# A change to a kernel

A Trainium2 kernel in raw Bass. Each change is traced through the code before it is run; then its result is given, and at the end why.

## The inputs

From the reference program:

~~~python
kernel_name = 'mk_seq_postln_d1_jaxref_r8_6734e9'
~~~

The reference program's inputs, by name, type and shape:

~~~text
L0_attn_x: float32 [8, 256, 128]
L0_attn_Wq: float32 [128, 128]
L0_attn_bq: float32 [128]
L0_attn_Wk: float32 [128, 8]
L0_attn_bk: float32 [8]
L0_attn_Wv: float32 [128, 8]
L0_attn_bv: float32 [8]
L0_attn_Wo: float32 [128, 128]
L0_attn_bo: float32 [128]
L0_ffn_g1: float32 [128]
L0_ffn_g2: float32 [128]
L0_ffn_wq: float32 [128, 1024]
L0_ffn_wk: float32 [128, 256]
L0_ffn_wv: float32 [128, 256]
L0_ffn_wo: float32 [1024, 128]
L0_ffn_router_w: float32 [128, 8]
L0_ffn_router_b: float32 [8]
L0_ffn_w1: float32 [8, 128, 256]
L0_ffn_w2: float32 [8, 128, 256]
L0_ffn_w3: float32 [8, 256, 128]
~~~

## The kernel

This version passes the check below. Parts that the changes do not touch are left out, as marked.

~~~python
from contextlib import ExitStack
import numpy as np
import concourse.bass as bass
from concourse import mybir
F32 = mybir.dt.float32
F32R = mybir.dt.float32r
BF16 = mybir.dt.bfloat16
ALU = mybir.AluOpType
ACT = mybir.ActivationFunctionType
AX = mybir.AxisListType
P = 128
NB, T, C = 8, 256, 128
NT = T // P
NTILES = NB * NT
H = 16
DA = C // H
DB = 64
HKV = 4
G = H // HKV
E, HID = 8, 256
# ... lines 21 to 35 left out
QA = DA * (H + 1)
# ... lines 37 to 60 left out
class Ring:
    def __init__(self, banks):
        self.banks, self.at = banks, {}
# ... lines 64 to 75 left out
        self.at[step, name] = len(self.at)
    def bank(self, step, name):
        return self.at[step, name] % self.banks
    def full(self, step, name):
# ... lines 80 to 83 left out
def consts():
# ... lines 85 to 87 left out
    fa = freq(DA, DA // 2)
# ... lines 89 to 94 left out
    sb = np.concatenate([-np.sin(ang), np.sin(ang)], -1)
# ... lines 96 to 100 left out
    full_tiles = np.tile(P * np.arange(4, dtype=np.float32), (P, 1))
    before = np.tile(np.tri(E, k=-1, dtype=np.float32).reshape(1, -1), (P, 1))
    places = np.tile(np.arange(sum(COUNT), dtype=np.float32), (P, 1))
    f = np.concatenate([np.eye(P), rot, iota + 1, E - iota, np.ones((P, P)), spare, full_tiles, before, places], 1) \
        .astype(np.float32)
    add_row = np.eye(P)
    add_row[0] = 1.0
    by_query = np.where(p[None, :] > p[:, None], NEG, 0.0)
    by_key = by_query.T.copy()
    top_row = np.zeros((P, P))
    top_row[0] = 1.0
    b = np.concatenate([np.eye(P), add_row, by_query, by_key, np.ones((P, P)), tri, top_row], 1)
    return f, b.astype(np.float32).astype(np.dtype("bfloat16"))
ROT = NT * DA * 2 + NT * DB * 2
CF_ID, CF_ROT, CF_IOTA, CF_DOWN, CF_ONES = 0, P, P + ROT, P + ROT + E, P + ROT + 2 * E
CF_SPARE = CF_ONES + P
CF_FULL = CF_SPARE + NTILES
CF_BEFORE, CF_PLACES = CF_FULL + 4, CF_FULL + 4 + E * E
# ... lines 119 to 132 stand in the diff
    with ExitStack() as ctx:
        inv_dram = nc.dram_tensor("inv_dram", (2 * H, P), F32, kind="Internal").ap()
        xs_dram = nc.dram_tensor("xs_dram", (ROWS + NB * T, C), F32, kind="Internal").ap()
        ys_dram = [nc.dram_tensor(f"ys_dram{i}", (P * n + 1, C), F32, kind="Internal").ap()
                   for i, n in enumerate(COUNT)]
        def rows(dram, lo, hi):
            return dram[P * lo:P * hi, :].rearrange("(t p) c -> p t c", p=P)
        def sb(name, shape, dt=F32):
            return ctx.enter_context(nc.sbuf_tensor(name, shape, dt))
        def psum(name, shape):
            return ctx.enter_context(nc.psum_tensor(name, shape, F32))
        def sem(name):
            return ctx.enter_context(nc.semaphore(name))
        ps_st = psum("ps_st", [P, 2, 2, 512])
        ps_r = psum("ps_r", [P, RING.banks, 512])
        cft = sb("cft", [P, CF])
        cbt = sb("cbt", [P, CB], BF16)
        ident = cft[:, CF_ID:CF_ID + P]
        ones_f = cft[:, CF_ONES:CF_ONES + P]
        rot_a = cft[:, CF_ROT:CF_ROT + 2 * NT * DA].rearrange("p (k t d) -> p k t d", k=2, t=NT)
        rot_b = cft[:, CF_ROT + 2 * NT * DA:CF_ROT + ROT].rearrange("p (k t d) -> p k t d", k=2, t=NT)
        tri = cbt[:, CB_TRI:CB_TRI + P]
        iota = cft[:, CF_IOTA:CF_IOTA + E]
        down = cft[:, CF_DOWN:CF_DOWN + E]
        spare = cft[:, CF_SPARE:CF_SPARE + NTILES]
        full_tiles = cft[:, CF_FULL:CF_FULL + 4]
        before = cft[:, CF_BEFORE:CF_BEFORE + E * E].rearrange("p (e f) -> p e f", e=E)
        places = cft[:, CF_PLACES:CF_PLACES + sum(COUNT)]
        ident_b = cbt[:, CB_ID:CB_ID + P]
        add_row = cbt[:, CB_ADD:CB_ADD + P]
        qmask = cbt[:, CB_QMASK:CB_QMASK + P]
# ... lines 164 to 179 stand in the diff
        xf_all = x_all
        kq_a = sb("kq_a", [P, E * HID], F32R)
        qta = kq_a[:, 0:4 * T].rearrange("p (b t) -> p b t", b=4)
        kta = kq_a[:, 4 * T:].rearrange("p (a t) -> p a t", a=4)
        lg_all = sb("lg_all", [P, NTILES, E])
        xT_a = sb("xT_a", [P, T])
        xT_b = sb("xT_b", [P, T])
        qbuf = [sb(f"qbuf{u}", [P, H * T], F32R) for u in range(2)]
        qhi = [b[:, 0:H // 2 * T].rearrange("p (j t) -> p j t", j=H // 2) for b in qbuf]
        qlo = [b[:, H // 2 * T:].rearrange("p (j t) -> p j t", j=H // 2) for b in qbuf]
        kbuf = [sb(f"kbuf{u}", [P, 4 * T + HKV // 2 * T], F32R) for u in range(2)]
        kdiag = [b[:, 0:4 * T].rearrange("p (j b t) -> p j b t", j=HKV // 2, b=2) for b in kbuf]
        klo = [b[:, 4 * T:].rearrange("p (j t) -> p j t", j=HKV // 2) for b in kbuf]
        pt = sb("pt", [P, 4, H, P])
        nrow = sb("nrow", [P, H, T], BF16)
        negmax = sb("negmax", [2 * H, P], BF16)
        nega = [sb(f"nega{t}", [H, P], F32R) for t in range(NT)]
# ... lines 197 to 202 stand in the diff
        qkr_a = sb("qkr_a", [P, NT, QA + DA])
        pvs = sb("pvs", [P, NT, 512])
        oTa = sb("oTa", [P, NT * C])
        y_a = sb("y_a", [P, NT, C])
        rda = sb("rda", [P, NT, H])
        va = [sb(f"va{u}", [P, NT, RG]) for u in range(2)]
        vb = [sb(f"vb{u}", [P, NT, HKV, DB]) for u in range(2)]
        pvb = [sb(f"pvb{u}", [P, HKV // 2, NT, 512]) for u in range(2)]
        smb = sb("smb", [P, NT, 512])
        flat2 = sb("flat2", [P, E * HID])
        flat0, flat1 = (b[:, :, :, :].rearrange("p a b c -> p (a b c)") for b in pvb)
        qz = flat2[:, 0:NT * H * RG].rearrange("p (t h r) -> p t h r", t=NT, h=H)
        oa_tok = flat2[:, NT * H * RG:NT * H * RG + NT * C].rearrange("p (t h d) -> p t h d", t=NT, h=H)
        prod_a = flat2[:, NT * (H * RG + C):NT * (H * RG + C + 2 * QA)].rearrange("p (i t k) -> p i t k", i=2, t=NT)
        w12_flat = pt[:, 2:4].rearrange("p a h t -> p (a h t)")
        w12 = w12_flat.rearrange("p (e w n) -> p e w n", e=E, w=2)
        w3_flat = flat0[:, 0:E * HID // P * C]
        w3s = flat0[:, 0:E * HID // P * C].rearrange("p (e k c) -> p e k c", e=E, k=HID // P)
        zeros = flat1[:, 0:4 * C]
        flat_q = qkr[:, :, :].rearrange("p t n -> p (t n)")
# ... lines 223 to 227 left out
        yg = [flat_p[i][:, 0:(hi - lo) * C].rearrange("p (t c) -> p t c", c=C) for i, (lo, hi) in enumerate(PASSES)]
# ... lines 229 to 260 left out
        ended = late[:, 928:928 + COUNT[0] * E]
        held, first, last = (late[:, 1096 + E * i:1096 + E * (i + 1)] for i in range(3))
        ahead = late[:, 1120:1120 + COUNT[0]]
        fits, score = (late[:, at:at + 2 * NTILES].rearrange("p (k t) -> p k t", k=2) for at in (736, 1220))
        inv_t = sb("inv_t", [P, 512 // RG])
        wy, wx = (late[:, at:at + NTILES] for at in (768, 784))
        fmv = late[:, 1140:1140 + 2 * NTILES].rearrange("p (t k) -> p t k", k=2)
        froot = late[:, 1172:1172 + 3 * NTILES].rearrange("p (k t) -> p k t", k=3)
        carrier = sb("carrier", [P, 1])
        map_in, share_in, keep_in = sem("map_in"), sem("share_in"), sem("keep_in")
        ch_in = sem("ch_in")
        oh_in, e_in, chain_r = sem("oh_in"), sem("e_in"), sem("chain_r")
        up_full = sem("up_full")
        a_in = sem("a_in")
        prod_e = sem("prod_e")
        hid_in = sem("hid_in")
        zx_in, z_dma, sc_in, sc_dma = sem("zx_in"), sem("z_dma"), sem("sc_in"), sem("sc_dma")
        xe_in = [[sem(f"xe_in{i}{k}") for k in range(len(CHUNKS_X[i]))] for i in range(2)]
        ys_dma = [sem("ys_dma0"), sem("ys_dma1")]
# ... lines 280 to 286 stand in the diff
        x0_in, x_in = sem("x0_in"), sem("x_in")
        prep = sem("prep")
        zeroed = sem("zeroed")
        full = sem("full")
        free = [sem(f"free{b}") for b in range(RING.banks)]
        sc_a, sc_b = sem("sc_a"), sem("sc_b")
        probs_a, probs_b = sem("probs_a"), sem("probs_b")
        xn_in = sem("xn_in")
        prod_in = sem("prod_in")
        rot_in = sem("rot_in")
        add_in = sem("add_in")
        v_in = sem("v_in")
        hi_in = sem("hi_in")
        kz_in = sem("kz_in")
        chain_k = sem("chain_k")
        chain_o = sem("chain_o")
        r_dma = [sem("r_dma0"), sem("r_dma1")]
        n_dma = sem("n_dma")
        s_dma = sem("s_dma")
# ... lines 306 to 320 left out
        def pt_a(kind):
            return pt[:, 2 + kind % 2]
        def counted(part):
            lo, hi = PARTS[part]
            return ps_r[:, RING.bank(NB - (part == 0), f"cnt{part}"), 0:2 * (hi - lo) * E] \
                .rearrange("p (k t e) -> p k t e", k=2, t=hi - lo)
        def ranked(i):
            lo, hi = PASSES[i]
            return ps_r[:, RING.bank(NB - 1 + i, f"rk{i}"), 0:(hi - lo + 1) * E].rearrange("p (t e) -> p t e", e=E)
        def emptied(eng, s, name):
            eng.wait_ge(free[RING.bank(s, name)], RING.freed(s, name) + 1)
        def filled(eng, s, name):
            eng.wait_ge(full, RING.full(s, name))
            return RING.bank(s, name)
        block = ctx.enter_context(nc.Block())
        @block.sync
        def _(sp):
            nc.sync.dma_start(cft[:, 0:CF_FIRST], cf[:, 0:CF_FIRST]).then_inc(w_in, 16)
            nc.sync.dma_start(wa[:, 0:C], Wq).then_inc(w_in, 16)
# ... lines 340 to 349 stand in the diff
            sp.wait_ge(wb_in, WB_IN)
            sp.wait_ge(zx_in, 1)
            nc.sync.dma_start(xs_dram[0:ROWS, :].rearrange("(e p j) c -> p e (j c)", e=E, p=P),
                              zeros.unsqueeze(1).broadcast_to([P, E, 4 * C])).then_inc(z_dma, 16)
            for i in range(2):
                nc.sync.dma_start(ys_dram[i][P * COUNT[i]:, :], zeros[0:1, 0:C]).then_inc(z_dma, 16)
            def divisors(s):
                sp.wait_ge(inv_sb, s)
                nc.sync.dma_start(inv_dram, sums[:, :]).then_inc(i_dma, 16)
                sp.wait_ge(i_dma, 16 * s)
                for b in range(2):
                    nc.sync.dma_start(oT[DB * b:DB * (b + 1)].rearrange("p k t g c -> p (k t g c)"),
                                      inv_dram[H * b:H * (b + 1), :].rearrange("(o h) c -> o (h c)", o=1)
                                      .broadcast_to([DB, H * P])) \
                        .then_inc(b_dma, 16)
            def row_of_max_a(s, t):
                emptied(sp, s, f"nm{t}")
                rows = qta[NROW::RG, :, P * t:P * (t + 1)]
                nc.sync.dma_start(rows.bitcast(F32), nega[t][:, :].bitcast(F32)).then_inc(r_dma[t], 16)
            for s in range(FIRST, NB):
                on = stages(s)
                if s + AHEAD["TA"] == NB:
                    sp.wait_ge(x1_in, NB)
                    for i, w in enumerate((w1, w2)):
# ... lines 374 to 378 left out
                if "SB" in on and s < NB - 1:
                    emptied(sp, s, "sm1")
                    for b in range(2):
                        nc.sync.dma_start(sums[H * b:H * (b + 1), :], smb[RG * b::DB].rearrange("p t c -> p (t c)")) \
# ... lines 383 to 385 left out
                if "MB" in on:
                    emptied(sp, s, "nmT")
                    for t in range(NT):
                        nc.sync.dma_start(nrow[0:1, :, P * t:P * (t + 1)],
                                          negmax[H * t:H * (t + 1), :]).then_inc(n_dma, 16)
            sp.wait_ge(oT_in, 1 + NB - 1)
            nc.sync.dma_start(w3s, w3.rearrange("e (k p) c -> p e k c", p=P)).then_inc(w3_in, 16)
            sp.wait_ge(sc_dma, 16 * (PASSES[0][1] - PASSES[0][0]))
            for k, (lo, hi) in enumerate(CHUNKS_X[0]):
                nc.sync.dma_start(xe[0][:, lo:hi, :], rows(xs_dram, lo, hi)).then_inc(xe_in[0][k], 16)
            for n, (i, g) in enumerate(GROUPS):
                emptied(sp, NB, f"dn{n}")
                nc.sync.dma_start(rows(ys_dram[i], g[0] - START[i], g[-1] + 1 - START[i]), ysb[:, n % 2, 0:len(g), :]) \
                    .then_inc(ys_dma[n % 2], 16)
            for i, (lo, hi) in enumerate(FINAL):
                sp.wait_ge(fin_in, i + 1)
                nc.sync.dma_start(out.rearrange("b (t p) c -> p (b t) c", p=P)[:, lo:hi, :],
                                  z_all[:, lo:hi, :]).then_inc(out_dma, 16)
# ... lines 404 to 419 stand in the diff
            ins.then_inc(prep, 1)
            pool.wait_ge(c_in, C_IN)
            nc.gpsimd.tensor_copy(nrow[:, :, :].rearrange("p h (t c) -> p (h t) c", t=NT),
                                  kmask.unsqueeze(1).broadcast_to([P, H * NT, P])).then_inc(prep, 1)
            def spread_a(n):
                pool.wait_ge(chain_k, n + 1)
                both = qkr_a[:, :, 0:QA].rearrange("p t (h d) -> p t h d", d=DA)
                high = hr[:, :, :].bitcast(F32).rearrange("p t (h d) -> p t h d", d=DA)
                nc.gpsimd.tensor_tensor(qz[:, :, :, 2 * DA:3 * DA], both[:, :, 0:H, :], high[:, :, 0:H, :],
                                        ALU.subtract)
                for i in range(2):
                    nc.gpsimd.tensor_copy(qz[:, :, :, DA * i:DA * (i + 1)], high[:, :, 0:H, :])
                places = kz[:, :, :].rearrange("p t (a r) -> p t a r", a=4)
                one, hi_k = (x[:, :, H:, :].broadcast_to([P, NT, 4, DA]) for x in (both, high))
                for i in (0, 2):
                    nc.gpsimd.tensor_copy(places[:, :, :, DA * i:DA * (i + 1)], hi_k)
                nc.gpsimd.tensor_tensor(places[:, :, :, DA:2 * DA], one, hi_k, ALU.subtract).then_inc(kz_in, 1)
            def add_rotary(s, t):
                for i in range(3):
                    emptied(pool, s, f"p{t}{i}")
                    w = 512 if i < 2 else HKV * DB
                    part = qkr[:, t, 512 * i:512 * i + w]
# ... lines 442 to 448 left out
            def keep_inputs(lo, hi, src):
                for k in range(lo, hi):
                    ins = nc.gpsimd.tensor_tensor(src[:, k - lo, :], src[:, k - lo, :],
                                                  wx[:, k:k + 1].broadcast_to([P, C]), ALU.mult)
# ... lines 453 to 456 left out
            for s in range(FIRST, NB):
# ... lines 458 to 469 left out
                if s == FIRST:
                    for z in range(2):
                        nc.gpsimd.memset(kdiag[z][:, :, :, :].bitcast(F32), 0.0).then_inc(zeroed, 1)
                    nc.gpsimd.memset(zeros, 0.0).then_inc(zx_in, 1)
                if "PB" in on:
                    pool.wait_ge(add_in, 6 * (s + 2) + 6)
                    if "SB" in on:
                        pool.wait_ge(full, RING.full(s, "sm1"))
                    nc.gpsimd.tensor_copy(vb[u][:, :, :, :].rearrange("p t k d -> p t (k d)"), qkr[:, :, QB:]) \
# ... lines 479 to 494 left out
            for k, (lo, hi) in enumerate(CHUNKS_X[1]):
                nc.gpsimd.dma_start(xe[1][:, lo - START[1]:hi - START[1], :], rows(xs_dram, lo, hi)) \
# ... lines 497 to 509 left out
        def _(pe):
            order = iter(RING.at)
            def fill(s, name):
                assert next(order) == (s, name)
                b, f = RING.bank(s, name), RING.freed(s, name)
                if f > 0:
                    pe.wait_ge(free[b], f)
                return ps_r[:, b, :]
            def mask_rows(s, name, i):
                o = fill(s, name)
                heads = 4 if i < 4 else 2
                o = o.rearrange("p (h k) -> p h k", h=heads)
                nc.tensor.matmul(o[:, :, P * (i >= 4):], ident_b, qmask.unsqueeze(1).broadcast_to([P, heads, P]),
                                 start=True, stop=False, skip_group_check=True)
                return o
            def turn_x(s, name, x):
                o = fill(s, name)
                for t in range(NT):
                    mm = nc.tensor.transpose(o[:, P * t:P * (t + 1)], x[:, t, :], ident)
# ... lines 529 to 534 stand in the diff
                    if t == 0:
# ... lines 536 to 542 stand in the diff
                kt, qt = BLOCKS[kind]
                if n or c:
                    pe.wait_ge(probs_a, E_A * n + 2 * c)
                if c == 0 and s >= 0:
                    pe.wait_ge(probs_b, E_B * (s + 1))
                pe.wait_ge(r_dma[qt], 16 * (n + 1))
                o = [ps_st[:, a // 2, a % 2, :].rearrange("p (h t) -> p h t", h=4) for a in range(4)]
                for a in range(4) if kind != OFF else ():
                    nc.tensor.matmul(o[a], ident_b, kmask.unsqueeze(1).broadcast_to([P, 4, P]), start=True, stop=False)
                for a in range(4):
                    rows = slice(RG * a, RG * a + NROW + 1)
                    mm = nc.tensor.matmul(o[a], kta[rows, a, P * kt:P * (kt + 1)], qta[rows, :, P * qt:P * (qt + 1)],
                                          start=kind == OFF, stop=True, tile_position=(RG * a, 0))
                    if a % 2:
                        mm.then_inc(sc_a, 1)
            def values_a(s, qt):
                n = s + AHEAD["SA"]
                o = fill(s, f"av{qt}")
                if qt == 0:
# ... lines 562 to 564 left out
                for i, (kind, kt) in enumerate(blocks):
                    for a in range(4):
                        mm = nc.tensor.matmul(o[RG * a:RG * (a + 1), :], va[n % 2][:, kt, :],
                                              pt_a(kind)[:, 4 * a:4 * a + 4, :], start=i == 0,
                                              stop=i == len(blocks) - 1, tile_position=(0, RG * a))
                mm.then_inc(full, 1)
            def turn_values(s):
                for t in range(NT):
                    o = fill(s, f"tv{t}")
                    if t == 0:
                        emptied(pe, s - 1, "av0")
                        emptied(pe, s - 1, "av1")
                    for b in range(4):
                        mm = nc.tensor.transpose(o[:, P * b:P * (b + 1)], pvs[:, t, P * b:P * (b + 1)], ident)
                    mm.then_inc(full, 1)
            def turn_out(s):
                for t in range(NT):
                    o = fill(s, f"ot{t}")
                    if t == 0:
                        emptied(pe, s, "tv0")
                        emptied(pe, s, "tv1")
                    nc.tensor.transpose(o[:, 0:P], oa_tok[:, t, :, :].rearrange("p h d -> p (h d)"), ident) \
                        .then_inc(full, 1)
            def project_a(s):
                o = fill(s, "qkv")
                emptied(pe, s, "ax")
                k = QA + DA
# ... lines 592 to 598 stand in the diff
                pe.wait_ge(kz_in, s + AHEAD["PA"] + 1)
                for t in range(NT):
                    o = fill(s, f"qT{t}")
                    for b in range(4):
                        mm = nc.tensor.transpose(o[:, P * b:P * (b + 1)],
                                                 qz[:, t, 4 * b:4 * b + 4, :].rearrange("p h r -> p (h r)"), ident)
                    mm.then_inc(full, 1)
                for t in range(NT):
                    o = fill(s, f"kT{t}")
                    for a in range(4):
                        mm = nc.tensor.transpose(o[:, P * a:P * (a + 1)], kz[:, t, P * a:P * (a + 1)], ident)
                    mm.then_inc(full, 1)
            def maxima_a(s, lo, hi):
                if "MA" not in stages(s):
                    return
                if lo == 0:
                    for name in ("qT0", "qT1", "kT0", "kT1"):
                        emptied(pe, s - 1, name)
                for i in range(lo, hi):
# ... lines 618 to 620 left out
                    nc.tensor.matmul(o, q, k, start=False, stop=True, skip_group_check=True).then_inc(full, 1)
            def max_rows_a(s, t):
                if "MA" in stages(s):
                    o = fill(s, f"nm{t}")
                    emptied(pe, s, ("am3", "am11")[t])
                    nc.tensor.transpose(o[0:H, 0:P], rmax_a[:, H * t:H * (t + 1)], ident).then_inc(full, 1)
            def project_out(s):
                for t in range(NT):
                    o = fill(s, f"bo{t}")
                    if t == 0:
                        pe.wait_ge(oT_in, 1 + s)
                    for j in range(H // 2):
                        mm = nc.tensor.matmul(o[:, 0:C], oT[:, j % 2, t, j // 2, :], wob[:, j, :],
                                              start=j == 0, stop=j == H // 2 - 1)
                    mm.then_inc(full, 1)
            def turn_tokens(s):
                o = fill(s, "xfT")
                pe.wait_ge(xf_in, s)
                for t in range(NT):
                    mm = nc.tensor.transpose(o[:, P * t:P * (t + 1)], xf[:, t, :], ident)
                mm.then_inc(full, 1)
            def logits(s):
                o = fill(s, "lg")
                emptied(pe, s, "xfT")
# ... lines 645 to 651 stand in the diff
                pe.wait_ge(oh_in, part + 1)
                fill(NB - (part == 0), f"cnt{part}")
                o = counted(part)
                nc.tensor.matmul(o, tri, oh_b[:, :, lo:hi, :], start=True, stop=False, skip_group_check=True)
                for i in range(hi - 1):
                    first = max(lo, i + 1)
                    mm = nc.tensor.matmul(o[:, :, first - lo:, :], cbt[:, CB_ONES:CB_ONES + P],
                                          oh_b[:, :, i, :].unsqueeze(2).broadcast_to([P, 2, hi - first, E]),
                                          start=False, stop=i == hi - 2, skip_group_check=True)
                mm.then_inc(full, 1)
            def ranks(i):
                lo, hi = PASSES[i]
                pe.wait_ge(ch_in, i + 1)
                fill(NB - 1 + i, f"rk{i}")
                o = ranked(i)
                nc.tensor.matmul(o[:, 0:hi - lo, :], tri, chosen[:, lo:hi, :], start=True, stop=False,
                                 skip_group_check=True)
                for k in range(lo, hi):
                    mm = nc.tensor.matmul(o[:, k - lo + 1:, :], cbt[:, CB_ONES:CB_ONES + P],
                                          chosen[:, k, :].unsqueeze(1).broadcast_to([P, hi - k, E]),
                                          start=False, stop=k == hi - 1, skip_group_check=True)
                mm.then_inc(full, 1)
            def wide_weights(s, qt):
                pe.wait_ge(probs_b, s * E_B + (2, NCH)[qt])
                for k in range(HKV // 2):
                    o = fill(s, f"ws{qt}{k}")
                    blocks = [DIAG0] if qt == 0 else [OFF, DIAG1]
                    for j, kind in enumerate(blocks):
                        for b in range(2):
                            hk = 2 * k + b
                            mm = nc.tensor.matmul(o[DB * b:DB * (b + 1), :], ones_f[:, 0:DB],
                                                  pt_b(kind)[:, G * hk:G * (hk + 1), :], start=j == 0,
                                                  stop=j == len(blocks) - 1, tile_position=(0, DB * b))
                    mm.then_inc(full, 1)
            def scores(s, pair):
# ... lines 687 to 702 left out
                for c, o in zip(chunks, banks):
                    kind, half = CHUNKS[c]
                    kt, qt = BLOCKS[kind]
                    kk, qq = slice(P * kt, P * (kt + 1)), slice(P * qt, P * (qt + 1))
                    for kl, ql in ((False, False), (True, False), (False, True)):
                        for b in range(2):
                            rows = slice(DB * b, DB * (b + 1))
                            k = klo[u][rows, half, kk] if kl else kdiag[u][rows, half, b, kk]
                            q = (qlo if ql else qhi)[u][rows, half::2, qq]
                            mm = nc.tensor.matmul(o[b], k, q, start=False, stop=ql, tile_position=(DB * b, 0))
                    mm.then_inc(sc_b, 1)
            def maxima(s, lo, hi):
                u = s % 2
                for i in range(lo, hi) if "MB" in stages(s) else ():
# ... lines 717 to 725 left out
                    mm.then_inc(full, 1)
            def max_rows(s):
                o = fill(s, "nmT")
                emptied(pe, s, "bm11")
                nc.tensor.transpose(o[0:NT * H, 0:P], rmax[:, :], ident).then_inc(full, 1)
            def values(s, i):
# ... lines 732 to 734 left out
                o = fill(s, f"bv{i}")
                pe.wait_ge(probs_b, s * E_B + (1, 2, 4, NCH)[i])
                blocks = [(DIAG0, 0)] if qt == 0 else [(OFF, 0), (DIAG1, 1)]
                for j, (kind, kt) in enumerate(blocks):
# ... lines 739 to 743 left out
                mm.then_inc(full, 1)
            def weights(s, qt):
# ... lines 746 to 752 left out
                for j, kind in enumerate(blocks):
                    for hk in range(HKV):
                        mm = nc.tensor.matmul(o[RG * hk:RG * (hk + 1), :], ones_f[:, 0:RG],
                                              pt_b(kind)[:, G * hk:G * (hk + 1), :], start=j == 0,
                                              stop=j == len(blocks) - 1, tile_position=(0, RG * hk))
                mm.then_inc(full, 1)
            def project(s, t):
                if t == 0:
                    emptied(pe, s, "bx")
                for i in range(3):
                    o = fill(s, f"p{t}{i}")
                    nc.tensor.matmul(o, xT_b[:, P * t:P * (t + 1)], wqkv[:, 512 * i:512 * (i + 1)],
                                     start=True, stop=True).then_inc(full, 1)
            def turn_qk(s, t):
                for i in range(3):
                    o = fill(s, f"r{t}{i}")
                    pe.wait_ge(add_in, 6 * (s + AHEAD["PB"]) + (3 * t + i + 1))
                    for j in range(4 if i < 2 else 2):
                        mm = nc.tensor.transpose(o[:, P * j:P * (j + 1)],
                                                 qkr[:, t, 512 * i + P * j:512 * i + P * (j + 1)], ident)
                    mm.then_inc(full, 1)
            def step(s):
# ... lines 775 to 777 left out
                if s == FIRST + 1:
                    pe.wait_ge(x_in, 16)
                    pe.wait_ge(c_in, C_IN)
                    pe.wait_ge(wo_in, 16)
                    pe.wait_ge(prep, 3)
                if s + AHEAD["PB"] == 0:
                    pe.wait_ge(wb_in, WB_IN)
# ... lines 785 to 862 left out
            def turn_slots(n, i, g):
                for k, (lo, hi) in enumerate(CHUNKS_X[i]):
# ... lines 865 to 867 left out
                for t, tile in enumerate(g):
                    mm = nc.tensor.transpose(o[:, P * t:P * (t + 1)], xe[i][:, tile - START[i], :], ident)
                mm.then_inc(full, 1)
# ... lines 871 to 879 left out
            def up(n, i, g):
# ... lines 881 to 883 left out
                for t, tile in enumerate(g):
# ... lines 885 to 887 left out
            def turn_hidden(n, g):
# ... lines 889 to 893 left out
                mm.then_inc(full, 1)
            def down(n, g):
                emptied(pe, NB, f"ht{n}")
                o = fill(NB, f"dn{n}")
                for t, tile in enumerate(g):
# ... lines 899 to 902 left out
                mm.then_inc(full, 1)
# ... lines 904 to 920 left out
            for n, (i, g) in enumerate(GROUPS):
# ... lines 922 to 932 left out
            turn_hidden(NG - 1, GROUPS[NG - 1][1])
            down(NG - 2, GROUPS[NG - 2][1])
            down(NG - 1, GROUPS[NG - 1][1])
        @block.vector
        def _(dve):
            def newton(root, chain, at):
                nc.vector.tensor_tensor(root.a[:, :], root.r0[:, :], root.r0[:, :], ALU.mult).then_inc(chain, 1)
                dve.wait_ge(chain, at + 1)
                nc.vector.tensor_tensor(root.a[:, :], root.a[:, :], root.v[:, :], ALU.mult).then_inc(chain, 1)
                dve.wait_ge(chain, at + 2)
                nc.vector.tensor_scalar(root.a[:, :], root.a[:, :], -0.5, 1.5, ALU.mult, ALU.add).then_inc(chain, 1)
                dve.wait_ge(chain, at + 3)
                nc.vector.tensor_tensor(root.r[:, :], root.r0[:, :], root.a[:, :], ALU.mult).then_inc(chain, 1)
                dve.wait_ge(chain, at + 4)
            def mean_square(src, root, chain, at, var):
                for t in range(NT):
                    nc.vector.tensor_tensor_reduce(junk[:, t, :], src[:, t, :], src[:, t, :], 1.0, 0.0, ALU.mult,
                                                   ALU.add, root.ss[:, t:t + 1]).then_inc(chain, 1)
# ... lines 951 to 957 stand in the diff
                    nc.vector.tensor_reduce(heads_of(i), ps_r[:, b, :].rearrange("p (h k) -> p h k", h=4 if i < 4 else 2),
                                            AX.X, ALU.max).then_inc(free[b], 1)
            def maxima_a(s, lo, hi):
                def heads(i):
                    r = rmax_a.rearrange("p (t a b) -> p t a b", t=NT, a=4)
                    return r[:, 0, :, i] if i < 4 else r[:, 1, 2 * (i % 2):2 * (i % 2) + 2, (i - 4) // 2]
                if "MA" in stages(s):
                    reduce_rows(s, "am", lo, hi, heads)
            def maxima(s, lo, hi):
                def heads(i):
                    r = rmax.rearrange("p (t k g) -> p t k g", t=NT, k=HKV)
                    return r[:, 0, :, i] if i < 4 else r[:, 1, 2 * (i % 2):2 * (i % 2) + 2, (i - 4) // 2]
                if "MB" in stages(s):
                    reduce_rows(s, "bm", lo, hi, heads)
            def rotate_a(s):
                n = s + AHEAD["PA"]
                b = filled(dve, s, "qkv")
                if n:
                    dve.wait_ge(kz_in, n)
                def heads(ap, lo, hi):
                    return ap[:, :, 0:QA].rearrange("p t (h d) -> p t h d", d=DA)[:, :, :, lo:hi]
                def tab(k, lo, hi):
                    return rot_a[:, k, :, lo:hi].unsqueeze(2).broadcast_to([P, NT, HA, hi - lo])
                src = ps_r[:, b, 0:NT * (QA + DA)].rearrange("p (t k) -> p t k", t=NT)
                m1, m2 = prod_a[:, 0], prod_a[:, 1]
                half = DA // 2
                nc.vector.tensor_tensor(heads(m1, 0, DA), heads(src, 0, DA), tab(0, 0, DA), ALU.mult)
                nc.vector.tensor_tensor(heads(m2, 0, half), heads(src, half, DA), tab(1, 0, half), ALU.mult)
                nc.vector.tensor_tensor(heads(m2, half, DA), heads(src, 0, half), tab(1, half, DA), ALU.mult) \
                    .then_inc(prod_in, 1)
                nc.vector.tensor_copy(va[n % 2][:, :, 0:DA], src[:, :, QA:]).then_inc(free[b], 1)
                dve.wait_ge(prod_in, n + 1)
                nc.vector.tensor_tensor(qkr_a[:, :, 0:QA], m1, m2, ALU.add).then_inc(rot_in, 1)
                dve.wait_ge(rot_in, n + 1)
                nc.vector.tensor_copy(hr[:, :, :], qkr_a[:, :, 0:QA]).then_inc(chain_k, 1)
            def normalise_a(s):
                m = s + AHEAD["TA"]
                for t in range(NT):
                    b = filled(dve, s, f"tv{t}")
                    o = ps_r[:, b, :].rearrange("p (h r) -> p h r", r=RG)
                    nc.vector.reciprocal(rda[:, t, :], o[:, :, DA]).then_inc(chain_o, 1)
                    dve.wait_ge(chain_o, 2 * m + (t + 1))
                    nc.vector.tensor_tensor(oa_tok[:, t, :, :], o[:, :, 0:DA],
                                            rda[:, t, :].unsqueeze(2).broadcast_to([P, H, DA]),
# ... lines 1002 to 1021 left out
            def layernorm_a(s):
# ... lines 1023 to 1025 left out
                for t in range(NT):
                    ins = nc.vector.tensor_scalar(x1_all[:, NT * m + t, :], y_a[:, t, :], mv[:, t, 0:1],
                                                  root_a.r[:, t:t + 1], ALU.subtract, ALU.mult)
                ins.then_inc(x1_in, 1)
                dve.wait_ge(x1_in, m + 1)
            def rotate(s, t):
                n = s + AHEAD["PB"]
                for i in range(3):
# ... lines 1034 to 1043 left out
                    def tab(k, lo, hi):
                        return rot_b[:, k, t, lo:hi].unsqueeze(1).broadcast_to([P, nh, hi - lo])
                    src, m2 = ps_r[:, b, 0:w], prod[:, (3 * t + i) % 2, 0:w]
                    if i == 2:
                        nc.vector.tensor_copy(qkr[:, t, QB:], ps_r[:, b, w:])
                    nc.vector.tensor_tensor(heads(qkr[:, t, 512 * i:512 * i + w], 0, DB), heads(src, 0, DB),
# ... lines 1050 to 1053 left out
            def split(s, t):
                u, n = s % 2, s + AHEAD["PB"]
                for i in range(3):
                    b = RING.bank(s, f"r{t}{i}")
                    dve.wait_ge(hi_in, 6 * n + (3 * t + i + 1))
                    cols = slice(P * t, P * (t + 1))
                    src = ps_r[:, b, :].rearrange("p (j t) -> p j t", j=4)
                    if i < 2:
                        ins = nc.vector.tensor_tensor(qlo[u][:, 4 * i:4 * i + 4, cols], src,
                                                      qhi[u][:, 4 * i:4 * i + 4, cols].bitcast(F32), ALU.subtract)
                    else:
                        for k in range(2):
                            half = slice(DB * k, DB * (k + 1))
                            ins = nc.vector.tensor_tensor(klo[u][half, :, cols], src[half, 0:2],
                                                          kdiag[u][half, :, k, cols].bitcast(F32), ALU.subtract)
# ... lines 1069 to 1072 left out
            def step(s):
                on, n, m = stages(s), s + AHEAD["PB"], s - 1
                if n == 0:
                    dve.wait_ge(wb_in, WB_IN)
                    dve.wait_ge(c_in, C_IN)
# ... lines 1078 to 1146 left out
            def invert_weights(s, t):
                turned = vb[0][:, :, :, :].rearrange("p t k d -> p (t k d)")
                for k in range(HKV // 2):
# ... lines 1150 to 1152 left out
                    link(V.reciprocal(inv_t[:, :], turned.rearrange("p (j r) -> p j r", r=RG)[:, :, 0]))
                    link(V.transpose(smb[:, k, :].rearrange("p (j r) -> p j r", r=RG),
                                     inv_t[:, :].unsqueeze(2).broadcast_to([P, 512 // RG, RG])))
# ... lines 1156 to 1166 left out
            def residual(s, m):
                for t in range(NT):
                    b = filled(dve, s, f"bo{t}")
                    TT(y[:, t, :], ps_r[:, b, 0:C], x1_all[:, NT * m + t, :], ALU.add).then_inc(free[b], 1)
                for t in range(NT):
                    emptied(dve, s, f"bo{t}")
# ... lines 1173 to 1178 left out
            def first_choices(part):
                lo, hi = PARTS[part]
                n = hi - lo
                here = slice(lo, hi)
                emptied(dve, NB - 2 + 2 * part, "lg")
                src = lg_all[:, here, :]
                for k in range(2):
                    link(V.tensor_reduce(top[:, k, here], src, AX.X, ALU.max))
                    link(TT(rt[:, 0, here], src, top[:, k, here].unsqueeze(2).broadcast_to([P, n, E]), ALU.is_equal))
                    link(TT(rt[:, 0, here], rt[:, 0, here], down.unsqueeze(1).broadcast_to([P, n, E]), ALU.mult))
                    link(V.tensor_reduce(ru[:, 0, here], rt[:, 0, here], AX.X, ALU.max))
                    link(TT(oh[:, k, here], rt[:, 0, here], ru[:, 0, here].unsqueeze(2).broadcast_to([P, n, E]),
# ... lines 1191 to 1196 left out
                TT(ru[:, 1, here], top[:, 1, here], top[:, 0, here], ALU.subtract).then_inc(oh_in, 1)
            def admit(part):
                lo, hi = PARTS[part]
                n = hi - lo
                here = slice(lo, hi)
# ... lines 1202 to 1206 left out
                for k, seen in enumerate((rt[:, 0, here], rv[:, here])):
                    link(V.scalar_tensor_tensor(oh[:, k, here], seen, float(CAP), oh[:, k, here], ALU.is_lt, ALU.mult))
                for k in range(2):
                    link(TT(rt[:, k, here], oh[:, k, here], iota.unsqueeze(1).broadcast_to([P, n, E]), ALU.mult))
                link(TT(rv[:, here], rt[:, 0, here], rt[:, 1, here], ALU.max))
                link(V.tensor_reduce(slot[:, 0, here], rv[:, here], AX.X, ALU.max))
                TT(chosen[:, here], iota.unsqueeze(1).broadcast_to([P, n, E]),
                   slot[:, 0, here].unsqueeze(2).broadcast_to([P, n, E]), ALU.is_equal).then_inc(ch_in, 1)
            def shares(lo, hi, count):
                here = slice(lo, hi)
# ... lines 1217 to 1222 left out
                link(TT(score[:, :, here], score[:, :, here], fits[:, :, here], ALU.subtract))
                link(TT(wy[:, here], fits[:, 0, here], fits[:, 1, here], ALU.add))
                TT(wx[:, here], score[:, 0, here], score[:, 1, here], ALU.add).then_inc(share_in, 1)
            def slots(i):
                lo, hi = PASSES[i]
                n, count = hi - lo, COUNT[i]
                here = slice(lo, hi)
# ... lines 1230 to 1232 left out
                link(TT(over[:, :, :], total.unsqueeze(2).broadcast_to([P, E, 4]),
                        full_tiles.unsqueeze(1).broadcast_to([P, E, 4]), ALU.is_gt))
                link(V.tensor_reduce(held, over[:, :, :], AX.X, ALU.add))
                link(TT(pref[:, :, :], held.unsqueeze(1).broadcast_to([P, E, E]), before, ALU.mult))
                link(V.tensor_reduce(first, pref[:, :, :], AX.X, ALU.add))
                link(V.tensor_scalar(last, first, float(P), float(P * START[i]), ALU.mult, ALU.add))
                TT(rt[:, 0, here], ranked(i)[:, 0:n, :], last.unsqueeze(1).broadcast_to([P, n, E]), ALU.add) \
# ... lines 1240 to 1248 left out
                link(TT(e3, places[:, 0:count].unsqueeze(2).broadcast_to([P, count, E]),
                        last.unsqueeze(1).broadcast_to([P, count, E]), ALU.is_ge))
# ... lines 1251 to 1300 left out
            def layernorm(f):
# ... lines 1302 to 1311 left out
                for i in range(lo, hi):
                    ins = V.tensor_scalar(z_all[:, i, :], z_all[:, i, :], fmv[:, i, 0:1], froot[:, 2, i:i + 1],
                                          ALU.subtract, ALU.mult)
# ... lines 1315 to 1346 left out
            for n, (i, g) in enumerate(GROUPS):
                gate(n, g)
                between(n, 0)
                if n > 0:
                    take_hidden(n - 1, GROUPS[n - 1][1])
                if n > 1:
                    take_outputs(n - 2, GROUPS[n - 2][1])
                between(n, 1)
            take_hidden(NG - 1, GROUPS[NG - 1][1])
            take_outputs(NG - 2, GROUPS[NG - 2][1])
            take_outputs(NG - 1, GROUPS[NG - 1][1])
            add_outputs(1)
            layernorm(0)
            add_outputs(2)
            layernorm(1)
        @block.scalar
        def _(act):
            nc.scalar.dma_start(x_all[:, 0:NT, :], x[0].rearrange("(t p) c -> p t c", p=P)).then_inc(x0_in, 16)
            nc.scalar.preload_act_table_set("natural_log_exp_and_others")
# ... lines 1366 to 1372 stand in the diff
                nc.scalar.dma_start(to, of).then_inc(wb_in, 16)
            def exp_a(s, c):
                n = s + AHEAD["SA"]
                kind, half = CHUNKS_A[c]
                act.wait_ge(sc_a, n * E_A + c + 1)
                nc.scalar.activation(pt_a(kind)[:, 8 * half:8 * half + 8, :],
                                     ps_st[:, c % 2, :, :].rearrange("p b (h t) -> p (b h) t", h=4),
                                     ACT.Exp, scale=DA ** -0.5).then_inc(probs_a, 1)
            def exp(s, c):
                if "SB" in stages(s):
                    kind, half = CHUNKS[c]
                    act.wait_ge(sc_b, s * E_B + c + 1)
                    nc.scalar.activation(pt_b(kind)[:, 8 * half:8 * half + 8, :],
                                         ps_st[:, c % 2, :, :].rearrange("p b (h t) -> p (b h) t", h=4),
                                         ACT.Exp, scale=DB ** -0.5).then_inc(probs_b, 1)
            def neg_max(s):
                b = filled(act, s, "nmT")
                if s + 1:
                    act.wait_ge(n_dma, 32 * (s + 1))
# ... lines 1392 to 1420 left out
            def take_values(s, i):
                if "SB" in stages(s):
                    b = filled(act, s, f"bv{i}")
# ... lines 1424 to 1432 left out
            def high_parts(s, t):
                u = s % 2
                for i in range(3):
                    b = filled(act, s, f"r{t}{i}")
                    src = ps_r[:, b, :].rearrange("p (j t) -> p j t", j=4)
                    cols = slice(P * t, P * (t + 1))
                    if i < 2:
                        ins = nc.scalar.activation(qhi[u][:, 4 * i:4 * i + 4, cols], src, ACT.Copy)
                    else:
                        for k in range(2):
                            half = slice(DB * k, DB * (k + 1))
# ... lines 1444 to 1448 left out
            def step(s):
                on, n, m = stages(s), s + AHEAD["PB"], s - 1
                if n == 0:
                    act.wait_ge(zeroed, 6)
# ... lines 1453 to 1528 left out
            for n, (i, g) in enumerate(GROUPS):
# ... lines 1530 to 1542 left out
def kernel(**inputs):
# ... lines 1544 to 1548 left out
    for name, a in [(n, inputs[n]) for n in _NAMES] + [("table_f32", cf), ("table_bf16", cb)]:
        a = np.ascontiguousarray(a)
        arrays[f"in_{name}"] = a
        args.append(nc.dram_tensor(f"in_{name}", a.shape, mybir.dt.from_np(a.dtype), kind="ExternalInput").ap())
# ... lines 1553 to 1556 left out
~~~

## The check

Each version is built for the chip and then run in the instruction-level simulator with its race detector on. The run must end, and the outputs must be finite and agree with the reference within bounds. A version can fail by a data race, a semaphore race, a deadlock, NaN or inf, wrong values, a read of memory that it has not written, or a refusal by the build. The simulator fills memory that was never written with NaN and refuses most reads of bytes that still belong to an earlier tile.

## Change 1, to the kernel above

~~~diff
--- before.py
+++ after.py
@@ -119,14 +119,17 @@
 CF = CF_PLACES + sum(COUNT)
 CB_ID, CB_ADD, CB_QMASK, CB_KMASK, CB_ONES, CB_TRI, CB_TOP = (P * i for i in range(7))
 CB = 7 * P
-WB_IN = 16 * 8
+WB_IN = 16 * 7
 CHAIN_A, CHAIN_B = 2 * NT + 4, 2 + 4
 E_A, E_B = len(CHUNKS_A), len(CHUNKS)
-RG = P // 4
 NROW = 3 * DA
 HA = H + 1
 HK = HID // P
-W_IN, C_IN = 16 * 8, 16 * 2
+RG = P // 4
+W_IN, C_IN = 16 * 9, 16 * 2
+NBIAS = QA + DA + C + E
+THIRDS = (0, RG, 2 * RG)
+BIAS_OPS = 7
 CF_FIRST = CF_ROT + 2 * NT * DA
 def build(nc, x, Wq, bq, Wk, bk, Wv, bv, Wo, bo, g1, g2, wq, wk, wv, wo, router_w, router_b,
           w1, w2, w3, cf, cb, out):
@@ -164,16 +167,15 @@
         kmask = cbt[:, CB_KMASK:CB_KMASK + P]
         top_row = cbt[:, CB_TOP:CB_TOP + P]
         wa = sb("wa", [P, QA + DA])
-        ba = sb("ba", [P, QA + DA])
+        bias3 = sb("bias3", [P, NBIAS], BF16)
+        ones3 = sb("ones3", [P, P], BF16)
+        ba3, bo3, rb3 = (bias3[:, lo:hi] for lo, hi in ((0, QA + DA), (QA + DA, QA + DA + C), (QA + DA + C, NBIAS)))
         woa = sb("woa", [P, C])
-        boa = sb("boa", [P, C])
-        first_row = sb("first_row", [P, P])
         wqkv = sb("wqkv", [P, (H + 2 * HKV) * DB])
         wob = sb("wob", [P, H * DB // P, C])
         g1b = sb("g1b", [P, C])
         g2b = sb("g2b", [P, C])
         rw = sb("rw", [P, E])
-        rb = sb("rb", [1, E])
         x_all = sb("x_all", [P, NTILES, C])
         x1_all = sb("x1_all", [P, NTILES, C])
         z_all = x1_all
@@ -197,6 +199,7 @@
         rmax_a = sb("rmax_a", [P, NT * H])
         rmax = sb("rmax", [P, NT * H])
         qkr = sb("qkr", [P, NT, QB + HKV * DB])
+        bias = qkr[:, 0, 0:NBIAS]
         prod = sb("prod", [P, 2, 512])
         hr = sb("hr", [P, NT, QA], F32R)
         kz = sb("kz", [P, NT, 4 * (P + RG)])
@@ -280,7 +283,7 @@
         yg_in = [sem(f"yg_in{i}") for i in range(len(GATHERS))]
         chain_f, fin_in = sem("chain_f"), sem("fin_in")
         inv_sb = sem("inv_sb")
-        w_in, c_in = sem("w_in"), sem("c_in")
+        w_in, c_in, bias_in = sem("w_in"), sem("c_in"), sem("bias_in")
         wb_in = sem("wb_in")
         w12_in, w3_in = sem("w12_in"), sem("w3_in")
         wo_in = sem("wo_in")
@@ -340,10 +343,11 @@
             nc.sync.dma_start(wa[:, C:C + DA], Wk).then_inc(w_in, 16)
             nc.sync.dma_start(wa[:, C + DA:], Wv).then_inc(w_in, 16)
             sp.wait_ge(prep, 1)
-            for i, b in enumerate((bq, bk, bv)):
-                lo = [0, C, C + DA][i]
-                nc.sync.dma_start(ba[0:1, lo:lo + b.shape[0]], b[None, :]).then_inc(w_in, 16)
-            nc.sync.dma_start(boa[0:1, :], bo[None, :]).then_inc(w_in, 16)
+            lo = 0
+            for b in (bq, bk, bv, bo, router_b):
+                hi = lo + b.shape[0]
+                nc.sync.dma_start(bias[0:2 * RG + 1:RG, lo:hi], b[None, :].broadcast_to([3, hi - lo])).then_inc(w_in, 16)
+                lo = hi
             nc.sync.dma_start(cbt[:, :], cb).then_inc(c_in, 16)
             nc.sync.dma_start(cft[:, CF_FIRST:], cf[:, CF_FIRST:]).then_inc(c_in, 16)
             nc.sync.dma_start(woa[:, :], Wo).then_inc(wo_in, 16)
@@ -404,16 +408,14 @@
             sp.wait_ge(out_dma, 16 * len(FINAL))
         @block.gpsimd
         def _(pool):
-            nc.gpsimd.memset(ba[:, :], 0.0)
-            nc.gpsimd.memset(boa[:, :], 0.0).then_inc(prep, 1)
-            nc.gpsimd.memset(first_row[:, :], 0.0).then_inc(zeroed, 1)
+            nc.gpsimd.memset(bias[:, :], 0.0).then_inc(prep, 1)
+            nc.gpsimd.memset(ones3[:, :], 0.0).then_inc(zeroed, 1)
             nc.gpsimd.memset(oT[:, 0, 0, 0, 0:1], 0.0).then_inc(oT_in, 1)
             nc.gpsimd.memset(kz[:, :, :], 0.0).then_inc(zeroed, 1)
             for u in range(2):
                 nc.gpsimd.memset(va[u][:, :, :], 0.0).then_inc(zeroed, 1)
             nc.gpsimd.memset(qz[:, :, :, :], 0.0)
             pool.wait_ge(zeroed, 4)
-            nc.gpsimd.memset(first_row[0:1, :], 1.0)
             nc.gpsimd.memset(kz[:, :, :].rearrange("p t (a r) -> p t a r", a=4)[:, :, :, NROW], 1.0)
             for u in range(2):
                 ins = nc.gpsimd.memset(va[u][:, :, DA:DA + 1], 1.0)
@@ -529,6 +531,7 @@
                 mm.then_inc(full, 1)
             pe.wait_ge(prep, 2)
             pe.wait_ge(w_in, W_IN)
+            pe.wait_ge(bias_in, BIAS_OPS)
             def project_out_a(s):
                 for t in range(NT):
                     o = fill(s, f"ao{t}")
@@ -536,7 +539,7 @@
                         emptied(pe, s, "ot0")
                         emptied(pe, s, "ot1")
                     nc.tensor.matmul(o[:, 0:C], oTa[:, P * t:P * (t + 1)], woa[:, :], start=True, stop=False)
-                    nc.tensor.matmul(o[:, 0:C], first_row[:, :], boa[:, :], start=False, stop=True).then_inc(full, 1)
+                    nc.tensor.matmul(o[:, 0:C], ones3[:, :], bo3, start=False, stop=True).then_inc(full, 1)
             def scores_a(s, c):
                 n = s + AHEAD["SA"]
                 kind = KINDS_A[c]
@@ -592,7 +595,7 @@
                 for t in range(NT):
                     nc.tensor.matmul(o[:, k * t:k * (t + 1)], xT_a[:, P * t:P * (t + 1)], wa[:, :],
                                      start=True, stop=False)
-                    mm = nc.tensor.matmul(o[:, k * t:k * (t + 1)], first_row[:, :], ba[:, :],
+                    mm = nc.tensor.matmul(o[:, k * t:k * (t + 1)], ones3[:, :], ba3,
                                           start=False, stop=True)
                 mm.then_inc(full, 1)
             def turn_qk_a(s):
@@ -645,7 +648,7 @@
                 for t in range(NT):
                     nc.tensor.matmul(o[:, E * t:E * (t + 1)], xfT[:, P * t:P * (t + 1)], rw[:, :],
                                      start=True, stop=False)
-                    mm = nc.tensor.matmul(o[:, E * t:E * (t + 1)], ones_f[0:1], rb[:, :], start=False, stop=True)
+                    mm = nc.tensor.matmul(o[:, E * t:E * (t + 1)], ones3[:, :], rb3, start=False, stop=True)
                 mm.then_inc(full, 1)
             def counts(part):
                 lo, hi = PARTS[part]
@@ -951,7 +954,17 @@
                 dve.wait_ge(chain, at + 2)
                 nc.vector.tensor_scalar(root.v[:, :], root.ss[:, :], 1.0 / C, EPS_RMS, ALU.mult, ALU.add) \
                     .then_inc(var, 1)
+            dve.wait_ge(zeroed, 1)
+            for r in THIRDS:
+                nc.vector.memset(ones3[r:r + 1, :], 1.0)
             dve.wait_ge(w_in, W_IN)
+            nc.vector.tensor_copy(bias3[:, :], bias[:, :]).then_inc(bias_in, 1)
+            dve.wait_ge(bias_in, 1)
+            for k, rows in enumerate((slice(RG, 2 * RG), slice(2 * RG, P), slice(2 * RG, P))):
+                nc.vector.tensor_tensor(bias[rows, :], bias[rows, :], bias3[rows, :], ALU.subtract).then_inc(bias_in, 1)
+                dve.wait_ge(bias_in, 2 * k + 2)
+                nc.vector.tensor_copy(bias3[rows, :], bias[rows, :]).then_inc(bias_in, 1)
+                dve.wait_ge(bias_in, 2 * k + 3)
             def reduce_rows(s, name, lo, hi, heads_of):
                 for i in range(lo, hi):
                     b = filled(dve, s, f"{name}{i}")
@@ -1366,7 +1379,7 @@
             act.wait_ge(w_in, W_IN)
             nc.scalar.dma_start(x_all[:, NT:, :], x[1:].rearrange("b (t p) c -> p (b t) c", p=P)).then_inc(x_in, 16)
             for to, of in ((wqkv[:, 0:H * DB], wq), (wqkv[:, H * DB:QB], wk), (wqkv[:, QB:], wv),
-                           (rw[:, :], router_w), (rb[:, :], router_b[None, :]),
+                           (rw[:, :], router_w),
                            (g1b[:, :], g1[None, :].broadcast_to([P, C])),
                            (g2b[:, :], g2[None, :].broadcast_to([P, C])),
                            (wob[:, :, :], wo.rearrange("(j p) c -> p j c", p=P))):
~~~

### Trace

**Step 1. The diff in order.**
- Constants: `WB_IN` goes from 16·8 to 16·7 and `W_IN` from 16·8 to 16·9. `RG` moves down. `NBIAS`, `THIRDS` and `BIAS_OPS = 7` are new.
- Buffers: `ba`, `boa`, `first_row` and `rb` go. `bias3` [128, NBIAS] and `ones3` [128, 128], both bf16, come, with views `ba3`, `bo3`, `rb3`. `bias` is a view of `qkr[:, 0, 0:NBIAS]`.
- Semaphore `bias_in` is new.
- SP: five bias DMAs go to rows 0, 32 and 64 of `bias`, counted on `w_in`.
- Pool: the memsets now clear `bias` (`prep`) and `ones3` (`zeroed`). The `first_row[0:1]` memset goes.
- PE: a wait on `bias_in`, and three bias matmuls with new operands.
- DVE: three memsets of `ones3` rows, then one copy and three subtract/copy pairs on `bias_in`.
- ACT: the `rb` load goes.

**Step 2. Names and widths.** `RG = P // 4` = 32 now stands after `NROW` and `HK`, neither of which uses it, and before `THIRDS`. DA = 8 and QA = 8·17 = 136, so QA+DA = 144 and NBIAS = 144+128+8 = 280. The views are columns 0:144, 144:272 and 272:280. The SP loop places bq at 0:128, bk at 128:136, bv at 136:144, bo at 144:272 and router_b at 272:280. That is the same order as `wa` (`C:C + DA` for Wk, then Wv). The last hi is 280 = NBIAS.

**Step 3. Semaphore totals.** On `w_in`: cft, Wq, Wk and Wv give 4, plus 5 biases, making 9 = 144/16. On `wb_in`: wq, wk, wv, rw, g1b, g2b and wob give 7. On `zeroed`: `ones3` 1, `kz` 1, `va` 2 and `kdiag` 2 make 6, and ACT waits 6. The pool's own wait of 4 comes after exactly 4 of them. On `prep`: `bias` 1, `ins` 2, `nrow` 3, as the PE waits expect. On `bias_in`: 1 + 3·2 = 7.

**Step 4. Is the DMA into `bias` legal and ordered?** The destination `bias[0:2 * RG + 1:RG, lo:hi]` is partitions 0, 32, 64, stepped in dim 0. The one-row step rule concerns compute engines; the rule for DMA is that partitions are taken from dim 0, which holds here. The same form appears in `qta[NROW::RG, ...]` and `smb[RG * b::DB]`. The source broadcasts along its outer dimension and names each destination element once. The memset signals `prep`, and `sp.wait_ge(prep, 1)` stands before the loop, so the zeros are not laid over the data. The DMAs cover disjoint columns, and readers wait for the full 144, so partial counts do not matter.

**Step 5. Could the DVE write of `ones3` race with the pool's zeroing?** `dve.wait_ge(zeroed, 1)` comes first, and the first instruction to raise `zeroed` is the `ones3` memset. All increments of that semaphore come from the pool queue. Value 1 therefore follows the zeroing. The engine-attached increment fires on completion over all eight cores. The memsets touch single partitions 0, 32 and 64, which are legal quadrant starts.

**Step 6. The split, by hand.** Let a row hold b.
- The copy gives `bias3` = bf16(b) = h in rows 0, 32, 64 and zero elsewhere; `bias_in` = 1.
- k=0, rows 32:64: `bias` becomes b−h, count 2, wait 2. The copy gives m = bf16(b−h), count 3, wait 3. Row 32 is finished.
- k=1, rows 64:128: `bias` becomes b−h, count 4. `bias3` becomes m, count 5.
- k=2, the same rows: `bias` becomes b−h−m, count 6. `bias3` becomes the last part l, count 7.

Row 0 = h, row 32 = m, row 64 = l; rows 96 and up stay zero. An fp32 mantissa of 24 bits fits three 8-bit parts for ordinary magnitudes, so h+m+l recovers b. Each subtract reads `bias[rows]` and `bias3[rows]` at the same start partition, so the Trainium skill's cross-quadrant hang for two SBUF inputs does not arise. The same skill page on VectorE says a same-engine read after write needs a semaphore, and each dependent pair has its wait: 1, 2, 3, and so on to 7.

**Step 7. Does the PE see `ones3` finished?** The three DVE memsets carry no increment. They precede the copies on a strict FIFO engine, and the dependent copies increment on completion. The chain to 7 contains six further completions after the first copy. `pe.wait_ge(bias_in, BIAS_OPS)` precedes every bias matmul, so both `ones3` and `bias3` are covered. The DVE itself waited on the pool's zeroing, and that order carries through to the PE.

**Step 8. The matmuls.** `ones3` as stationary is K=128, M=128, with ones in three rows, so each output partition receives h+m+l. Outputs: `project_a` at k = 144 columns (0:144, 144:288), `project_out_a` at 128, `logits` at 8 per t. All fit one bank and match the moving widths. Both operands of each added matmul are bf16. Mixing element types inside one PSUM group is safe because accumulation is fp32 and `start` sits only on the first matmul; `scores_a` likewise puts a bf16 mask and F32R products in one group. In `project_a` the start at t=1 clears bank bits after the t=0 group has ended, and data is kept. `logits` formerly needed `rb` through `wb_in`; `rb3` now comes through `bias_in`, already met.

**Step 9. Does borrowing `qkr` collide?** The borrowed bytes are 280 fp32 in t=0. Printed writers of `qkr` are the DVE's `rotate` (the V copy, the rotary product) and the pool's `add_rotary`. `rotate` is in the same DVE queue after `dve.wait_ge(bias_in, 7)`. `add_rotary` adds onto what that stage produced, gated by `emptied(pool, s, ...)`, that is, by the DVE's release of the bank, whose PE products themselves follow the PE's wait of 7. The `flat_q` views are left out. No printed early access conflicts.

**Step 10. Deadlock and scope.** Pool clears without waiting; SP needs `prep` 1; DVE needs `zeroed` 1 and `w_in` 144; PE needs `bias_in` 7. ACT needs `w_in` 144. No arrow returns. The DVE loop binds `rows` in the vector function, which would hide the outer `rows(dram, lo, hi)`, but no printed vector line calls it; the DMAs that do stand in sync and gpsimd. SBUF shrinks: 576+512+512+32 bytes leave, 560+256 come.

**Step 11. Weighing.** No fault was found on the printed lines. The riskiest new access is the temporary `bias` in `qkr`, closed by the DVE's final wait on 7 and the PE's `pe.wait_ge(bias_in, BIAS_OPS)`. The left-out users of `qkr` or of the removed names are the remaining uncertainty. The forecast is a pass.

Verdict before the run: it passes the check (chance of passing: 88 in 100).

### Result

The version passed the check. It also gave the right result on a Trainium2 chip.

## Why change 1 passed

A near version failed with a data race:

~~~text
RaceCondition: Serialization hazard (Pool instruction with Q7 core 2 writing SBUF partitions 32-47 then Pool instruction with Q7 core 0 writing SBUF partitions 32-47): the earlier instruction is Pool instruction #11 and engine Pool is only synchronized with Pool instructions through #10 when the current instruction issues; two Q7 cores both reading, or both writing, the same 16 SBUF partitions at the same time can corrupt data and hang the Pool engine (seen on trn2 hardware). Make the Pool engine wait for the earlier instruction's completion before it issues the current one.
Earlier instruction:
I-238 :  PL Memset out=[dt.float32@flat2_set:[[2048, 128], [1, 1024]]] mode=Const constant=0 
[cut]
~~~

From that version to this one:

~~~diff
--- before.py
+++ after.py
@@ -417,6 +417,4 @@
             nc.gpsimd.memset(qz[:, :, :, :], 0.0)
             pool.wait_ge(zeroed, 4)
-            for r in THIRDS:
-                nc.gpsimd.memset(ones3[r:r + 1, :], 1.0)
             nc.gpsimd.memset(kz[:, :, :].rearrange("p t (a r) -> p t a r", a=4)[:, :, :, NROW], 1.0)
             for u in range(2):
@@ -957,4 +955,7 @@
                 nc.vector.tensor_scalar(root.v[:, :], root.ss[:, :], 1.0 / C, EPS_RMS, ALU.mult, ALU.add) \
                     .then_inc(var, 1)
+            dve.wait_ge(zeroed, 1)
+            for r in THIRDS:
+                nc.vector.memset(ones3[r:r + 1, :], 1.0)
             dve.wait_ge(w_in, W_IN)
             nc.vector.tensor_copy(bias3[:, :], bias[:, :]).then_inc(bias_in, 1)
~~~

The place most easily broken is the setting of rows 0, 32 and 64 of `ones3`. The near version did it on Pool with `nc.gpsimd.memset(ones3[r:r + 1, :], 1.0)`, just after `nc.gpsimd.memset(qz[:, :, :, :], 0.0)`. That memset carries no increment, so `pool.wait_ge(zeroed, 4)`, which counts the `ones3`, `kz` and two `va` clears, does not cover it.

The message's earlier instruction writes 128 partitions of `flat2`, 1024 values each. That is `qz`: 2·16·32 = 1024. The message does not print the current instruction; it is likely the r = 32 memset.

The rule comes from the message together with the settled counting of cores from the operand's start partition. With start 32, core 0 writes partitions 32-47, while core 2 may still be writing them for `qz`. Different buffers do not help.

This version sets the rows with `nc.vector.memset(ones3[r:r + 1, :], 1.0)`, so no Q7 core takes part. `dve.wait_ge(zeroed, 1)` puts them after Pool's clear, and `pe.wait_ge(bias_in, BIAS_OPS)` puts the matmuls after the later DVE chain. The printed Pool memsets on `kz` and `va` that come next after `qz` start at partition 0 and keep the same core map. The original `first_row[0:1, :]` also started at 0, which protected it.

The trace in hindsight. The forecast was right, but the trace did not reach the deciding risk. Step 5 came nearest: it ordered Pool's clear before the DVE memsets and checked their start partitions. It never asked how Q7 cores divide a Pool operand starting at 32 or 64. Step 11 named the temporary `bias` in `qkr` as the riskiest access, while the near run failed over the engine that sets the `ones3` rows.

The recount agrees: 144 on `w_in`, 112 on `wb_in`, 6 on `zeroed`, 7 on `bias_in`, and 280 columns. Steps 9 and 11 left open the unprinted users of `qkr` and of the removed names; the pass settles those for the checker. Correct output on the chip agrees for the run made there.

To carry over. When small row writes at start partitions other than 0 are placed on Pool, recount which Q7 core touches which 16 partitions and compare with every Pool instruction not yet waited for, even one on another buffer. If the writes sit on VectorE instead, check the wait on Pool's clear and the wait before the reader.
